# A change to a kernel

A Trainium2 kernel in raw Bass. Each change is traced through the code before it is run; then its result is given, and at the end why.

## The inputs

From the reference program:

~~~python
kernel_name = 'mk_adj_preln_d4_adj_512_2d96b9'
~~~

The reference program's inputs, by name, type and shape:

~~~text
x: float32 [3327, 512]
adj: int32 [3327, 3327]
L0_gnn_W_self: float32 [512, 512]
L0_gnn_b_self: float32 [512]
L0_gnn_W_nb: float32 [512, 512]
L0_gnn_b_nb: float32 [512]
L0_gnn_W_comb: float32 [1024, 512]
L0_gnn_b_comb: float32 [512]
L1_gnn_W: float32 [8, 512, 64]
L1_gnn_a: float32 [8, 128]
L2_gnn_W: float32 [4, 128, 128]
L2_gnn_a: float32 [4, 256]
L3_gnn_W: float32 [512, 512]
L3_gnn_a1: float32 [512]
L3_gnn_a2: float32 [512]
~~~

## The kernel

This version passes the check below. Parts that the changes do not touch are left out, as marked.

~~~python
import concourse.bass as bass
from concourse import mybir
from contextlib import ExitStack
N, D, P = 3327, 512, 128
NT = 26
NEG = -9000000000000000.0
HEADS = [1, 8, 4, 1]
FP32 = mybir.dt.float32
I32 = mybir.dt.int32
ALU = mybir.AluOpType
ACT = mybir.ActivationFunctionType
AX = mybir.AxisListType
class Turns:
    def __init__(self, nc, ctx, name):
        self.sems = {(e, n): ctx.enter_context(nc.semaphore(f"{name}_{e}{n}")) for e in ENGINES for n in (1, 16)}
        self.items = []
        self.last = None
    def turn(self, engine, fn, amount=1):
        item = {"engine": engine, "fn": fn, "amount": amount, "wait": None, "to": None}
        if self.last is not None:
            n = self.last["amount"]
            self.last["to"] = item["wait"] = self.sems[engine, n]
        self.items.append(item)
        self.last = item
    def dma(self, fn):
        self.turn("sync", fn, 16)
    def loop(self, count, body):
        self.turn("sync", None)
        outer, self.items = self.items, []
        start = {"engine": "sync", "fn": None, "amount": 1, "wait": None, "to": None}
        self.items.append(start)
        self.last = start
        body()
        self.turn("sync", None)
        inner, self.items = self.items, outer
        self.items.append({"engine": "loop", "count": count, "items": inner})
        after = {"engine": "sync", "fn": None, "amount": 1, "wait": None, "to": None}
        self.items.append(after)
        self.last = after
    def emit(self, e, name, items=None, i=None):
        for item in self.items if items is None else items:
            if item["engine"] == "loop":
                if any(x["engine"] == name for x in item["items"]):
                    with e.Fori(0, item["count"]) as k:
                        self.emit(e, name, item["items"], k)
                continue
            if item["engine"] != name:
                continue
            if item["wait"] is not None:
                e.wait_ge(item["wait"], 16 if item["wait"] is self.sems[name, 16] else 1)
                e.sem_clear(item["wait"])
            last = item["fn"](e, i) if item["fn"] else None
            if item["to"] is not None:
                if last is None:
                    e.sem_inc(item["to"], 1)
# ... lines 56 to 68 stand in the diff
    def rows(x):
        return x.rearrange("(k p) o -> p k o", p=P)
    def transposed(dst, src):
        for k in range(4):
            def tr(e, i, k=k):
                for c in range(4):
                    last = e.transpose(ps[:, c * P:(c + 1) * P], src[:, c, k * P:(k + 1) * P], ident)
                return last
            T.turn("tensor", tr)
            T.turn("vector", lambda e, i, k=k: e.tensor_copy(dst[:, k, :], ps))
    for which, (w, b, half) in enumerate([("W_nb", "b_nb", 1), ("W_self", "b_self", 0)]):
        T.dma(lambda e, i, w=w: e.dma_start(A, rows(dr[w])))
        T.dma(lambda e, i, half=half: e.dma_start(B, rows(dr["W_comb"][half * D:(half + 1) * D, :])))
        T.dma(lambda e, i, b=b: e.dma_start(g["bcol"], dr[b].rearrange("(k p) -> p k", p=P), allow_slow_non_contiguous=True))
        transposed(C, A)
        for k in range(4):
            def mm(e, i, k=k):
                for c in range(4):
                    last = e.matmul(ps, C[:, c, k * P:(k + 1) * P], B[:, c, :], start=c == 0, stop=c == 3)
# ... lines 88 to 90 left out
        T.dma(lambda e, i, which=which: e.dma_start(dr["PW"][which], A.rearrange("p k o -> p (k o)")))
        def mb(e, i, which=which):
            for c in range(4):
                last = e.matmul(pr[0:1, :], g["bcol"][:, c:c + 1], B[:, c, :],
# ... lines 95 to 97 left out
    T.dma(lambda e, i: e.dma_start(row[0:1, 1, :], dr["b_comb"].rearrange("(a n) -> a n", a=1)))
    T.turn("vector", lambda e, i: e.tensor_tensor(row[0:1, 0, :], pr[0:1, :], row[0:1, 1, :], ALU.add))
    T.dma(lambda e, i: e.dma_start(dr["PB"], row[0:1, 0, :]))
    def scores(l):
        F = D // HEADS[l]
        for s in range(2):
            if l < 3:
                src = dr[f"a{l}"][:, s * F:(s + 1) * F].rearrange("(q h) o -> q h o", q=1)
                dst = row[0:1, 0, :].rearrange("q (h o) -> q h o", o=F)
            else:
                src, dst = dr[f"a3{s}"].rearrange("(q o) -> q o", q=1), row[0:1, 0, :]
            T.dma(lambda e, i, src=src, dst=dst: e.dma_start(dst, src))
            T.turn("tensor", lambda e, i: e.matmul(ps, g["ones"][0:1, :], row[0:1, 0, :], start=True, stop=True))
# ... lines 111 to 117 stand in the diff
        T.dma(lambda e, i, h=h: e.dma_start(A[:, :, h * 64:(h + 1) * 64],
                                            dr["W1"][h].rearrange("(k p) o -> p k o", p=P)))
    scores(1)
    T.dma(lambda e, i: e.dma_start(B[:, :, 0:P], dr["W2"].rearrange("h p o -> p h o")))
    parts = [[(0, 1), (1, -1), (2, -1), (3, -1)], [(1, 1), (0, 1), (3, -1), (2, 1)],
             [(2, 1), (3, 1), (0, 1), (1, -1)], [(3, 1), (2, -1), (1, 1), (0, 1)]]
    for q in range(4):
        for b in range(4):
            c, sign = parts[q][b]
            dst = A[:, b, :].rearrange("p (h q o) -> p h q o", h=4, q=4)[:, :, q, :]
            T.turn("vector", lambda e, i, dst=dst, c=c, sign=sign: e.tensor_scalar(
                dst, B[:, :, c * 32:(c + 1) * 32], float(sign), None, ALU.mult))
    scores(2)
# ... lines 131 to 133 left out
def chain_dense(T, nc, g, dr):
    f = g["f"]
    ident, ps, ps2, ps3 = g["ident"], g["ps"], g["ps2"], g["ps3"]
    WE = g["WE"]
    hT = f(0, 4 * N).rearrange("p (k n) -> p k n", n=N)
    WH = f(13312, 26 * D).rearrange("p (t o) -> p t o", o=D)
    base = 13312 * 2
    DB, U = f(base, N), f(base + 3328, N)
    ADJ = f(base + 6656, N).bitcast(I32)
    V = f(base + 9984, N)
    PT = f(base + 13312, NT * P).rearrange("p (t i) -> p t i", i=P)
# ... lines 145 to 148 left out
    XT, YT, VT, H, HT, BI = (f(b2 + D * k, D) for k in range(6))
    W = f(b2 + 3328, 4 * D).rearrange("p (k o) -> p k o", k=4)
    W2 = f(b2 + 3328 + 4 * D, 4 * D).rearrange("p (k o) -> p k o", k=4)
    st = g["small"]
    WDB = f(x0, 4 * P).rearrange("p (k i) -> p k i", i=P)
# ... lines 154 to 171 left out
    for l in range(4):
        NH, F = HEADS[l], D // HEADS[l]
        T.dma(lambda e, i, l=l: e.dma_start(W.rearrange("p k o -> p (k o)"), dr["PW"][0 if l == 0 else l + 1]))
# ... lines 175 to 179 left out
        def nodes(l=l, NH=NH):
# ... lines 181 to 187 left out
            def tr(e, i):
                for k in range(4):
                    last = e.transpose(ps[:, k * P:(k + 1) * P], H[:, k * P:(k + 1) * P], ident)
# ... lines 191 to 193 left out
            for k in range(4):
                T.dma(lambda e, i, k=k: e.dma_start(dr["HT"][k, :, at(e, i)], HT[:, k * P:(k + 1) * P]))
            def product(w, n, to):
                def mm(e, i):
                    for k in range(4):
                        last = e.matmul(ps[:, 0:n], HT[:, k * P:(k + 1) * P], w(k), start=k == 0, stop=k == 3)
                    return last
                T.turn("tensor", mm)
            product(lambda k: W[:, k, :], D, None)
            T.turn("vector", lambda e, i: e.tensor_copy(YT, ps))
            T.dma(lambda e, i: e.dma_start(dr["WH"][at(e, i), :], YT))
            if l == 0:
                product(lambda k: W2[:, k, :], D, None)
# ... lines 207 to 213 stand in the diff
        for k in range(4):
            T.dma(lambda e, i, k=k: e.dma_start(hT[:, k, :], dr["HT"][k, :, 0:N]))
        T.dma(lambda e, i: e.dma_start(WH[:, 0:NT - 1, :], dr["WH"][0:(NT - 1) * P, :].rearrange("(t p) o -> p t o", p=P)))
        T.dma(lambda e, i: e.dma_start(WH[0:N - (NT - 1) * P, NT - 1, :], dr["WH"][(NT - 1) * P:N, :]))
# ... lines 218 to 224 stand in the diff
                        for k in range(4):
                            last = e.matmul(ps[:, 0:n], WDB[:, k, :], hT[:, k, j:j + n], start=k == 0, stop=k == 3)
                        return last
                    T.turn("tensor", db)
                    T.turn("vector", lambda e, i, j=j, n=n: e.tensor_copy(DB[:, j:j + n], ps[:, 0:n]))
            def rows(l=l, h=h, F=F):
                T.dma(lambda e, i: e.dma_start(ADJ, dr["adj"][at(e, i), :]))
                if l == 0:
                    T.turn("vector", lambda e, i: e.tensor_scalar(U, ADJ, 0.0, None, ALU.is_gt))
                    T.turn("vector", lambda e, i: e.tensor_reduce(st[:, 10:11], U, AX.X, ALU.add))
                    T.turn("vector", lambda e, i: e.tensor_scalar(st[:, 10:11], st[:, 10:11], 1.0, None, ALU.max))
                else:
                    T.dma(lambda e, i: e.dma_start(st[:, 15:16], dr["S"][at(e, i), h:h + 1], allow_slow_non_contiguous=True))
# ... lines 238 to 250 left out
                for c in range(0, NT, 4):
                    js = [(j, min(P, N - j * P)) for j in range(c, min(c + 4, NT))]
                    def tr(e, i, js=js, c=c):
                        for j, n in js:
                            last = e.transpose(ps[0:n, (j - c) * P:(j - c + 1) * P], U[:, j * P:j * P + n], ident)
                        return last
                    T.turn("tensor", tr)
                    full = [j for j, n in js if n == P]
                    T.turn("vector", lambda e, i, c=c, m=len(full): e.tensor_copy(
                        PT[:, c:c + m, :], ps[:, 0:m * P].rearrange("p (t i) -> p t i", i=P)))
                    for j, n in js[len(full):]:
                        T.turn("vector", lambda e, i, j=j, n=n, c=c: e.tensor_copy(
                            PT[0:n, j, :], ps[0:n, (j - c) * P:(j - c + 1) * P]))
                def mm(e, i):
                    for j in range(NT):
                        n = min(P, N - j * P)
                        last = e.matmul(ps2[:, 0:F], PT[0:n, j, :], WH[0:n, j, h * F:(h + 1) * F],
                                        start=j == 0, stop=j == NT - 1)
                    return last
                T.turn("tensor", mm)
                T.turn("vector", lambda e, i: e.tensor_scalar(V[:, 0:F], ps2[:, 0:F], st[:, 12:13], None, ALU.mult))
# ... lines 272 to 277 stand in the diff
def program(nc, ins, out):
    dr = {k: ins[v] for k, v in _W.items()}
    dr.update(x=ins["x"], adj=ins["adj"], out=out)
    with ExitStack() as ctx:
        def scratch(name, shape):
            return nc.dram_tensor(name, shape, FP32, kind="Internal").ap()
        dr["PW"] = scratch("PW", [5, P, 4 * D])
        dr["PB"] = scratch("PB", [1, D])
        dr["XS"] = scratch("XS", [3, N, D])
        dr["Y"] = scratch("Y", [N, D])
        dr["V"] = scratch("V", [N, D])
# ... lines 289 to 297 stand in the diff
        g = {"f": f, "arena_words": words, "ident": misc[:, 0:128], "ones": misc[:, 128:256],
             "WE": misc[:, 256:448].rearrange("p (l k h) -> p l k h", l=3, k=4),
# ... lines 300 to 318 stand in the diff
    import concourse.bacc as _bacc
    from concourse import mybir as _mybir
    from concourse.bass_utils import run_bass_kernel_spmd as _run
    nc = _bacc.Bacc("TRN2", target_bir_lowering=False, num_devices=1)
    arrays, args = {}, {}
    for name in _INS:
        a = _np.ascontiguousarray(inputs[name])
        arrays[f"in_{name}"] = a
        args[name] = nc.dram_tensor(f"in_{name}", a.shape, _mybir.dt.from_np(a.dtype), kind="ExternalInput").ap()
    out = nc.dram_tensor("out_0", (N, D), _mybir.dt.float32, kind="ExternalOutput").ap()
    program(nc, args, out)
    r = _run(nc, [arrays], core_ids=[0])
    return r.results[0]["out_0"]
~~~

## The check

Each version is built for the chip and then run in the instruction-level simulator with its race detector on. The run must end, and the outputs must be finite and agree with the reference within bounds. A version can fail by a data race, a semaphore race, a deadlock, NaN or inf, wrong values, a read of memory that it has not written, or a refusal by the build. The simulator fills memory that was never written with NaN and refuses most reads of bytes that still belong to an earlier tile.

## Change 1, to the kernel above

~~~diff
--- before.py
+++ after.py
@@ -56,13 +56,18 @@
                 else:
                     last.then_inc(item["to"], item["amount"])
 ENGINES = ["sync", "tensor", "vector", "scalar", "gpsimd"]
-def rsqrt_steps(y, var, hv, t):
+def rsqrt_steps(y, var, hv, t, wide=False):
     guess = float(0x5F3759DF - (1 << 30) - (1 << 22))
     yield lambda e: e.tensor_scalar(hv, var, 1e-5, -0.5, ALU.add, ALU.mult)
     yield lambda e: e.tensor_scalar(y.bitcast(I32), hv.bitcast(I32), -0.5, guess, ALU.mult, ALU.add)
     for _ in range(3):
-        yield lambda e: e.tensor_scalar(t, hv, y, y, ALU.mult, ALU.mult)
-        yield lambda e: e.tensor_scalar(y, t, 1.5, y, ALU.add, ALU.mult)
+        if wide:
+            yield lambda e: e.tensor_tensor(t, y, y, ALU.mult)
+            yield lambda e: e.tensor_tensor(t, t, hv, ALU.mult)
+            yield lambda e: e.scalar_tensor_tensor(y, t, 1.5, y, ALU.add, ALU.mult)
+        else:
+            yield lambda e: e.tensor_scalar(t, hv, y, y, ALU.mult, ALU.mult)
+            yield lambda e: e.tensor_scalar(y, t, 1.5, y, ALU.add, ALU.mult)
 def chain_prep(T, nc, g, dr):
     ident, A, B, C, ps = g["ident"], g["wa"], g["wb"], g["wc"], g["ps"]
     WE, row, pr = g["WE"], g["brow"], g["ps2"]
@@ -111,7 +116,7 @@
             for k in range(4):
                 T.turn("vector", lambda e, i, k=k: e.tensor_tensor(C[:, k, :], A[:, k, :], ps, ALU.mult))
             T.turn("vector", lambda e, i, s=s: e.tensor_reduce(
-                WE[:, l - 1, :, s * 8:s * 8 + HEADS[l]],
+                WE[:, l - 1, :, 8 - s * 8:8 - s * 8 + HEADS[l]],
                 C.rearrange("p k (h o) -> p k h o", o=F), AX.X, ALU.add))
         T.dma(lambda e, i: e.dma_start(dr["PW"][l + 1], A.rearrange("p k o -> p (k o)")))
     for h in range(8):
@@ -207,7 +212,7 @@
                 T.turn("vector", lambda e, i: e.tensor_tensor(YT, ps, BI, ALU.add))
                 T.dma(lambda e, i: e.dma_start(dr["V"][at(e, i), :], YT))
             else:
-                product(lambda k: WE[:, l - 1, k, 0:NH], NH, None)
+                product(lambda k: WE[:, l - 1, k, 8:8 + NH], NH, None)
                 T.turn("vector", lambda e, i: e.tensor_copy(st[:, 16:16 + NH], ps[:, 0:NH]))
                 T.dma(lambda e, i: e.dma_start(dr["S"][at(e, i), 0:NH], st[:, 16:16 + NH], allow_slow_non_contiguous=True))
         T.loop(NT, nodes)
@@ -218,7 +223,7 @@
         for h in range(NH):
             if l:
                 T.turn("vector", lambda e, i, l=l, h=h: e.tensor_copy(
-                    WDB, WE[:, l - 1, :, 8 + h:9 + h].broadcast_to([P, 4, P])))
+                    WDB, WE[:, l - 1, :, h:h + 1].broadcast_to([P, 4, P])))
                 for j in range(0, N, D):
                     n = min(D, N - j)
                     def db(e, i, j=j, n=n):
@@ -272,6 +277,597 @@
                 T.dma(lambda e, i: e.dma_start(dr["Y"][at(e, i), h * F:(h + 1) * F], V[:, 0:F]))
             T.loop(NT, rows)
     T.loop(NT, lambda: add_layer(4, dr["out"]))
+BF16 = mybir.dt.bfloat16
+FP16 = mybir.dt.float16
+U8 = mybir.dt.uint8
+U32 = mybir.dt.uint32
+NC = 5
+NK = 16
+SEG = 416
+NSEG = 8
+ROW = 520
+FAR = 4096.0
+class Queues:
+    def __init__(self, nc, ctx):
+        self.nc, self.ctx = nc, ctx
+        self.sem = {e: ctx.enter_context(nc.semaphore(f"q_{e}")) for e in ENGINES[1:]}
+        self.count = dict.fromkeys(self.sem, 0)
+        self.slots = {}
+        self.marks = {}
+        self.items = {e: [] for e in ENGINES}
+    def op(self, engine, fn, key=None):
+        if key is not None:
+            self.count[engine] += 1
+            assert key not in self.marks, key
+            self.marks[key] = (self.sem[engine], self.count[engine])
+        self.items[engine].append((fn, self.sem[engine] if key is not None else None, 1))
+    def dma(self, engine, fn, slot, key):
+        if slot not in self.slots:
+            self.slots[slot] = [self.ctx.enter_context(self.nc.semaphore(f"d_{slot}")), 0]
+        s = self.slots[slot]
+        s[1] += 16
+        self.marks[key] = (s[0], s[1])
+        self.items[engine].append((fn, s[0], 16))
+    def wait(self, engine, *keys):
+        for key in keys:
+            self.items[engine].append((None, key, 0))
+    def emit(self, e, name):
+        met = {}
+        for fn, x, n in self.items[name]:
+            if fn is None:
+                sem, value = self.marks[x]
+                if met.get(id(sem), 0) < value:
+                    met[id(sem)] = value
+                    e.wait_ge(sem, value)
+            else:
+                last = fn(e)
+                if x is not None:
+                    last.then_inc(x, n)
+class Thread:
+    def __init__(self):
+        self.ops = []
+    def __call__(self, fn, *after, key=None, dep=True):
+        self.ops.append((fn, after, key, dep))
+def merged(Q, *threads):
+    threads = [t for t in threads if t.ops]
+    at = sorted(((n + 0.5) / len(t.ops), k, n) for k, t in enumerate(threads) for n in range(len(t.ops)))
+    last = {}
+    for _, k, n in at:
+        fn, after, key, dep = threads[k].ops[n]
+        if dep and n:
+            Q.wait("vector", last[k])
+        Q.wait("vector", *after)
+        last[k] = ("v", Q.count["vector"])
+        Q.op("vector", fn, last[k])
+        if key is not None:
+            Q.marks[key] = Q.marks[last[k]]
+def sparse(Q, nc, g, dr):
+    f, psum = g["f"], g["psum"]
+    ident, WE, SEL = g["ident"], g["WE"], g["sel"]
+    V, S, T, G, SP = "vector", "scalar", "tensor", "gpsimd", "sync"
+    HALF = NSEG * SEG // 2
+    NG = 4
+    at = [0]
+    def take(n, shape=None, dt=None):
+        v = f(at[0], n)
+        at[0] += n
+        if dt is not None:
+            v = v.bitcast(dt)
+        return v if shape is None else v.rearrange(shape[0], **shape[1])
+    X = take(NT * D, ("p (t o) -> p t o", dict(o=D)))
+    Sb = take(NT * 160, ("p (t e) -> p t e", dict(t=NT)), U8)
+    STb = take(NT * 160, ("p (t e) -> p t e", dict(t=NT)), U8)
+    K1 = take(NT * 20, ("p (t c k) -> p t c k", dict(c=NC, k=NK)), U8)
+    WL = [take(4 * D, ("p (k o) -> p k o", dict(k=4))) for _ in range(2)]
+    IDX = take(NT * 6, ("p (t c) -> p t c", dict(c=6)), U32)
+    SM = take(2 * NT * 16, ("p (a t h) -> p a t h", dict(a=2, h=16)))
+    R = take(NT * 18, ("p (t c) -> p t c", dict(c=18)))
+    NEGM = take(NT * NK, ("p (t k) -> p t k", dict(k=NK)))
+    DEG, END, FL, RDEG, HS = take(NT), take(NT), take(NT), take(NT), take(4 * NT, ("p (k t) -> p k t", dict(k=4)))
+    UPPER = take(P)
+    I128, K16, EC, ROWID = take(P), take(NK), take(NC), take(1)
+    hsum, mrow = take(4), take(ROW)
+    small = [take(20) for _ in range(2)]
+    fl = take(4)
+    H = take(D)
+    HT = [take(D, ("p (k i) -> p k i", dict(k=4))) for _ in range(2)]
+    WO = [take(ROW) for _ in range(2)]
+    shared = at[0]
+    ADJ = [take(N + 1) for _ in range(3)]
+    IO = take(HALF // 2, None, FP16)
+    MARK = [take(HALF, None, FP16) for _ in range(2)]
+    CAND, CAND2 = take(64), take(64)
+    VO = take(D)
+    tmp16 = take(NK)
+    kk, colf, z5 = take(NC), take(NC), take(NC)
+    tmp80 = take(NC * NK, ("p (c k) -> p c k", dict(c=NC)))
+    E640, A640, STF = take(640), take(320, None, FP16), take(640)
+    ST6, MV = take(NT * 6, ("p (t c) -> p t c", dict(c=6))), take(NT * 2, ("p (t c) -> p t c", dict(c=2)))
+    RS, NM, HV, TT = take(NT), take(NT), take(NT), take(NT)
+    assert at[0] <= g["arena_words"], at[0]
+    at[0] = shared
+    GB = [take(NC * ROW, ("p (c o) -> p c o", dict(c=NC))) for _ in range(NG)]
+    PG = [take(D) for _ in range(3)]
+    ST32 = take(640)
+    DK = take(NC * NK * 8)
+    EM = take(NK * 8)
+    U5 = take(NC * 8, ("p (c h) -> p c h", dict(c=NC)))
+    P2 = [take(NC * 8, ("p (c h) -> p c h", dict(c=NC))) for _ in range(2)]
+    Y = take(D)
+    VT = [take(D) for _ in range(2)]
+    Y2 = VT[0]
+    rden, u8 = take(8), take(8)
+    assert at[0] <= g["arena_words"], at[0]
+    p_ell, p_q, p_t, p_den, p_small = psum[:, 0, :], psum[:, 1, :], psum[:, 4, :], psum[:, 7, :], psum[:, 7, :]
+    p_num = [psum[:, 2, :], psum[:, 3, :]]
+    p_wh = psum[:, 5:7, :].rearrange("p b o -> p (b o)")
+    def rows(t):
+        return min(P, N - t * P)
+    def parts(t):
+        return [(0, P)] if t < NT - 1 else [(0, 112), (112, rows(t))]
+    def pool(fn, key, *after):
+        if pool.last:
+            Q.wait(G, pool.last)
+        Q.wait(G, *after)
+        Q.op(G, fn, key)
+        pool.last = key
+    pool.last = None
+    def iota(out, pattern, base, mult, key):
+        pool(lambda e: e.iota(out, pattern=pattern, base=base, channel_multiplier=mult,
+                              allow_small_or_imprecise_dtypes=True), key)
+    def pieces(engine, dst, src, t, slot, key):
+        keys = []
+        for q, (a, b) in enumerate(parts(t)):
+            Q.dma(engine, lambda e, a=a, b=b: e.dma_start(dst(a, b), src(a, b)), f"{slot}_{q}", (*key, q))
+            keys.append((*key, q))
+        return keys
+    def done(key, t):
+        return [(*key, q) for q in range(len(parts(t)))]
+    def load_adj(t):
+        if t >= 3:
+            Q.wait(SP, ("mark", t - 3))
+        if t == NT - 1:
+            Q.wait(SP, "adjpad")
+        buf = ADJ[t % 3].bitcast(I32)
+        pieces(SP, lambda a, b: buf[a:b, 0:N], lambda a, b: dr["adj"][t * P + a:t * P + b, :], t, f"adj{t % 3}", ("adj", t))
+    def weights(l, key):
+        slot, which = {0: (0, 0), 10: (1, 1), 1: (0, 2), 2: (1, 3), 3: (0, 4)}[l]
+        Q.dma(SP, lambda e: e.dma_start(WL[slot].rearrange("p k o -> p (k o)"), dr["PW"][which]), f"wl{slot}", key)
+    pool(lambda e: e.memset(X[96:P, NT - 1, :], 0.0), "xpad")
+    for m in range(2):
+        pool(lambda e, m=m: e.memset(MARK[m], 0.0), ("mark0", m))
+    iota(IO, [[1, HALF]], 1, 0, "io")
+    iota(E640, [[1, 640]], 0, 0, "e640")
+    iota(I128, [[1, P]], 1, 0, "i128")
+    iota(K16, [[1, NK]], 0, 0, "k16")
+    iota(EC, [[P, NC]], 0, 1, "ec")
+    iota(ROWID, [[0, 1]], 1, 1, "rowid")
+    pool(lambda e: e.memset(UPPER, 1.0), "upper0")
+    pool(lambda e: e.affine_select(out=UPPER, in_=UPPER, compare_op=ALU.is_gt, fill=0.0, base=0,
+                                   pattern=[[1, P]], channel_multiplier=-1), "upper")
+    pool(lambda e: e.memset(mrow, 0.0), "mrow0")
+    pool(lambda e: e.memset(SM.rearrange("p a t h -> p (a t h)"), 0.0), "sm0")
+    load_adj(0)
+    Q.dma(SP, lambda e: e.dma_start(X[:, 0:13, :], dr["x"][0:13 * P, :].rearrange("(t p) o -> p t o", p=P)), "xa", "xa")
+    load_adj(1)
+    Q.dma(SP, lambda e: e.dma_start(X[:, 13:25, :], dr["x"][13 * P:25 * P, :].rearrange("(t p) o -> p t o", p=P)), "xb", "xb")
+    Q.wait(SP, "xpad")
+    pieces(SP, lambda a, b: X[a:b, NT - 1, :], lambda a, b: dr["x"][(NT - 1) * P + a:(NT - 1) * P + b, :], NT - 1, "xc", ("xc",))
+    load_adj(2)
+    weights(0, ("w", 0))
+    weights(10, ("w", 10))
+    Q.wait(SP, "mrow0")
+    Q.dma(SP, lambda e: e.dma_start(dr["T"][0][N:N + 1, :], mrow[0:1, 0:D]), "zero", "zero")
+    Q.dma(SP, lambda e: e.dma_start(g["brow"][0:1, 0, :], dr["PB"]), "bias", "bias")
+    norm = Thread()
+    for t in range(NT):
+        norm(lambda e, t=t: e.bn_stats(ST6[:, t, :], X[:, t, :]),
+             *(["xa"] if t == 0 else ["xb"] if t == 13 else done(("xc",), t) + ["xpad"] if t == NT - 1 else []), dep=False)
+    for t in range(NT):
+        norm(lambda e, t=t: e.bn_aggr(MV[:, t, :], ST6[:, t, :]), dep=t == 0)
+    for fn in rsqrt_steps(RS, MV[:, :, 1], HV, TT, True):
+        norm(fn)
+    norm(lambda e: e.scalar_tensor_tensor(NM, MV[:, :, 0], -1.0, RS, ALU.mult, ALU.mult), key="ln0")
+    merged(Q, norm)
+    def node_h(t, m, scale, bias, *after):
+        n = rows(t)
+        Q.wait(S, *after)
+        if m:
+            Q.wait(S, ("tr", m - 1))
+        Q.op(S, lambda e: e.activation(H[0:n, :], X[0:n, t, :], ACT.Relu, bias=bias[0:n, :], scale=scale[0:n, :]), ("h", m))
+    def node_tr(t, m):
+        n = rows(t)
+        Q.wait(T, ("h", m))
+        if m:
+            Q.wait(T, ("ht", m - 1))
+        for k in range(4):
+            Q.op(T, lambda e, k=k: e.transpose(p_t[:, k * P:k * P + n], H[0:n, k * P:(k + 1) * P], ident[0:n, 0:n]),
+                 ("tr", m) if k == 3 else None)
+    def node_ht(t, m, sums):
+        n = rows(t)
+        ht = HT[m % 2]
+        Q.wait(S, ("tr", m))
+        if m >= 2:
+            Q.wait(S, ("proj", m - 2))
+        if sums:
+            for k in range(4):
+                Q.op(S, lambda e, k=k: e.activation(ht[:, k, 0:n], p_t[:, k * P:k * P + n], ACT.Copy,
+                                                    accum_out=HS[:, k, t:t + 1]), ("ht", m) if k == 3 else None)
+        else:
+            Q.op(S, lambda e: e.activation(ht[:, :, 0:n], p_t.rearrange("p (k i) -> p k i", k=4)[:, :, 0:n], ACT.Copy),
+                 ("ht", m))
+    def mark(t):
+        Q.wait(S, *done(("adj", t), t), ("mark0", t % 2))
+        if t >= 2:
+            Q.wait(S, ("scan", t - 2))
+        Q.op(S, lambda e: e.activation(MARK[t % 2][:, 0:N], ADJ[t % 3].bitcast(I32)[:, 0:N], ACT.Sign), ("mark", t))
+    def scan(t):
+        v = Thread()
+        mk = MARK[t % 2]
+        v(lambda e: e.tensor_tensor(mk.rearrange("p (a n) -> p a n", a=2), mk.rearrange("p (a n) -> p a n", a=2),
+                                    IO.unsqueeze(1).broadcast_to([P, 2, HALF]), ALU.mult), ("mark", t), "io")
+        for s in range(NSEG):
+            v(lambda e, s=s: e.max(CAND[:, s * 8:s * 8 + 8], mk[:, s * SEG:(s + 1) * SEG]), dep=s == 0,
+              key=("scan", t) if s == NSEG - 1 else None)
+        r = R[:, t, :]
+        v(lambda e: e.tensor_scalar(CAND2[:, 32:64], CAND[:, 32:64], 0.0, float(HALF), ALU.is_gt, ALU.mult))
+        v(lambda e: e.tensor_reduce(FL[:, t:t + 1], CAND.rearrange("p (s k) -> p s k", k=8)[:, :, 7], AX.X, ALU.max), dep=False)
+        v(lambda e: e.tensor_tensor(CAND[:, 32:64], CAND[:, 32:64], CAND2[:, 32:64], ALU.add))
+        v(lambda e: e.max(r[:, 0:8], CAND))
+        v(lambda e: e.match_replace(CAND2, r[:, 0:8], CAND, 0.0))
+        v(lambda e: e.max(r[:, 8:16], CAND2))
+        v(lambda e: e.tensor_scalar(tmp16, r[:, 0:16], 0.0, 0.0, ALU.is_gt, ALU.add, accum_out=DEG[:, t:t + 1]))
+        v(lambda e: e.tensor_scalar(tmp16[:, 0:1], DEG[:, t:t + 1], 0.0, float(N + 1), ALU.is_equal, ALU.mult))
+        v(lambda e: e.tensor_scalar(DEG[:, t:t + 1], DEG[:, t:t + 1], 1.0, None, ALU.max), key=("deg", t))
+        v(lambda e: e.tensor_tensor(r[:, 0:1], r[:, 0:1], tmp16[:, 0:1], ALU.add), dep=False)
+        v(lambda e: e.tensor_copy(r[:, 17:18], ROWID), "rowid", dep=False)
+        v(lambda e: e.tensor_scalar(NEGM[:, t, :], K16, DEG[:, t:t + 1], -1e30, ALU.is_ge, ALU.mult), "k16", dep=False,
+          key=("r", t))
+        return v
+    def off(t):
+        Q.wait(T, ("deg", t), "upper")
+        if t:
+            Q.wait(T, ("end", t - 1))
+        Q.op(T, lambda e: e.matmul(p_small[:, 0:1], UPPER, DEG[:, t:t + 1], start=True, stop=True), ("off", t))
+    def lists(t):
+        v = Thread()
+        r = R[:, t, :]
+        v(lambda e: e.tensor_copy(r[:, 16:17], p_small[:, 0:1]), ("off", t), ("r", t))
+        v(lambda e: e.tensor_tensor(END[:, t:t + 1], DEG[:, t:t + 1], p_small[:, 0:1], ALU.add), key=("end", t), dep=False)
+        v(lambda e: e.tensor_scalar(A640, E640, r[:, 16:17], None, ALU.is_ge), "e640")
+        v(lambda e: e.scalar_tensor_tensor(STF, E640, END[:, t:t + 1], A640, ALU.is_lt, ALU.mult),
+          *([("stb", t - 1), ("edges", t - 1)] if t else []), key=("stf", t))
+        pe = p_q[:, 0:NC * 18].rearrange("p (c k) -> p c k", k=18)
+        v(lambda e: e.tensor_tensor(kk, EC, pe[:, :, 16], ALU.subtract), ("edges", t), "ec")
+        v(lambda e: e.tensor_tensor(K1[:, t, :, :], K16.unsqueeze(1).broadcast_to([P, NC, NK]),
+                                    kk.unsqueeze(2).broadcast_to([P, NC, NK]), ALU.is_equal))
+        v(lambda e: e.tensor_tensor(Sb[:, t, :].rearrange("p (c i) -> p c i", c=NC), I128.unsqueeze(1).broadcast_to([P, NC, P]),
+                                    pe[:, :, 17:18].broadcast_to([P, NC, P]), ALU.is_equal), "i128", dep=False)
+        v(lambda e: e.tensor_tensor(tmp80, K1[:, t, :, :], pe[:, :, 0:NK], ALU.mult), key=("sb", t))
+        v(lambda e: e.tensor_reduce(colf, tmp80, AX.X, ALU.add))
+        v(lambda e: e.tensor_scalar(z5, colf, 0.0, FAR, ALU.is_equal, ALU.mult))
+        v(lambda e: e.scalar_tensor_tensor(IDX[:, t, 0:NC], colf, -1.0, z5, ALU.add, ALU.add), key=("idx", t))
+        return v
+    def edges(t):
+        Q.wait(T, ("stf", t))
+        if t:
+            Q.wait(T, ("sb", t - 1))
+        for c in range(NC):
+            Q.op(T, lambda e, c=c: e.matmul(p_q[:, c * 18:(c + 1) * 18], STF[:, c * P:(c + 1) * P], R[:, t, :], start=True, stop=True),
+                 ("edges", t) if c == NC - 1 else None)
+    def stb(t):
+        Q.wait(S, ("stf", t))
+        Q.op(S, lambda e: e.activation(STb[:, t, :], STF, ACT.Copy), ("stb", t))
+    def own(t, which):
+        n = rows(t)
+        key = ("pa", "pb")[which]
+        Q.wait(T, ("ht", t), ("w", 10 * which), "bias")
+        if t:
+            Q.wait(T, (("wo", "vo")[which], t - 1))
+        dst = p_num[which]
+        for k in range(4):
+            last = k == 3 and which == 0
+            Q.op(T, lambda e, k=k, last=last: e.matmul(dst[0:n, :], HT[t % 2][:, k, 0:n], WL[which][:, k, :], start=k == 0,
+                                                       stop=last), (key, t) if last else None)
+        if which:
+            Q.op(T, lambda e: e.matmul(dst[0:n, :], g["ones"][0:1, 0:n], g["brow"][0:1, 0, :], start=False, stop=True), (key, t))
+            Q.marks["proj", t] = Q.marks[key, t]
+    def own_out(t, which):
+        n = rows(t)
+        buf = VO if which else WO[0]
+        dst = p_num[which]
+        name = ("tout", "vout")[which]
+        Q.wait(S, (("pa", "pb")[which], t))
+        if t:
+            Q.wait(S, *done((name, 0, t - 1), t - 1))
+        Q.op(S, lambda e: e.activation(buf[0:n, 0:D], dst[0:n, :], ACT.Copy), (("wo", "vo")[which], t))
+        Q.wait(SP, (("wo", "vo")[which], t))
+        to = dr["V"] if which else dr["T"][0]
+        pieces(SP, lambda a, b: to[t * P + a:t * P + b, :], lambda a, b: buf[a:b, 0:D], t, name, (name, 0, t))
+    mark(0)
+    for t in range(NT + 1):
+        if t < NT:
+            if t == 0:
+                node_h(0, 0, RS[:, 0:1], NM[:, 0:1], "ln0")
+                node_tr(0, 0)
+                node_ht(0, 0, False)
+            if t + 1 < NT:
+                mark(t + 1)
+                if t + 1 == NT - 4:
+                    pool(lambda e: e.memset(ADJ[(NT - 1) % 3][96:P, :], 0.0), "adjpad", ("mark", NT - 4))
+                node_h(t + 1, t + 1, RS[:, t + 1:t + 2], NM[:, t + 1:t + 2], "ln0")
+            own(t, 0)
+        if t:
+            edges(t - 1)
+        if t < NT:
+            if t + 1 < NT:
+                node_tr(t + 1, t + 1)
+            own(t, 1)
+            off(t)
+        merged(Q, *([scan(t)] if t < NT else []), *([lists(t - 1)] if t else []))
+        if t:
+            stb(t - 1)
+        if t < NT:
+            if t + 3 < NT:
+                load_adj(t + 3)
+            if t + 1 < NT:
+                node_ht(t + 1, t + 1, False)
+            own_out(t, 0)
+            own_out(t, 1)
+    end = Thread()
+    end(lambda e: e.tensor_reduce(fl[:, 0:1], FL, AX.X, ALU.max), ("idx", NT - 1))
+    end(lambda e: e.tensor_reduce(fl[:, 1:2], R[:, :, 15], AX.X, ALU.max), dep=False)
+    end(lambda e: e.tensor_reduce(fl[:, 2:3], END, AX.X, ALU.max), dep=False)
+    end(lambda e: e.reciprocal(RDEG, DEG), dep=False)
+    end(lambda e: e.tensor_scalar(fl[:, 2:3], fl[:, 2:3], float(NC * P), None, ALU.is_gt))
+    end(lambda e: e.tensor_reduce(fl[:, 3:4], fl[:, 0:3], AX.X, ALU.max), key="fl")
+    Q.wait(T, "fl", ("end", NT - 1))
+    Q.op(T, lambda e: e.matmul(p_small[:, 0:1], g["ones"], fl[:, 3:4], start=True, stop=True), "flag0")
+    end(lambda e: e.tensor_scalar(g["flag"], p_small[:, 0:1], 0.5, None, ALU.is_gt), "flag0", key="flag")
+    merged(Q, end)
+    for s in range(NG):
+        pool(lambda e, s=s: e.memset(GB[s].rearrange("p c o -> p (c o)"), 0.0), ("g0", s), "flag", ("stb", NT - 1),
+             ("vo", NT - 1), *done(("vout", 0, NT - 1), NT - 1))
+    pool(lambda e: e.memset(VT[(NT - 1) % 2][96:P, :], 0.0), "vpad")
+    def layer(l):
+        NH, F = HEADS[l], D // HEADS[l]
+        width = ROW if l else D
+        par = l % 2
+        if l < 3:
+            Q.wait(SP, ("mean", l - 1) if l >= 1 else ("proj", NT - 1), ("proj", NT - 1))
+            weights(l + 1, ("w", l + 1))
+        def gather(t):
+            i, s = l * NT + t, t % NG
+            if t == 0:
+                Q.wait(G, *[k for u in range(NT) for k in done(("tout", l, u), u)], ("meanout", l) if l else "zero",
+                       *[("g0", u) for u in range(NG)], ("idx", NT - 1))
+            if t >= NG:
+                Q.wait(G, ("pg", i - NG))
+            elif l:
+                Q.wait(G, *[("pg", l * NT - u) for u in range(1, NG + 1)])
+            for c in range(NC):
+                Q.dma(G, lambda e, c=c: e.indirect_dma_start(
+                    GB[s][:, c, 0:width], None, dr["T"][l],
+                    bass.IndirectOffsetOnAxis(ap=IDX[:, t, c:c + 1], axis=0), bounds_check=N, oob_is_err=False),
+                    f"g{s}{c}", ("g", i, c))
+        def sel(t):
+            i = l * NT + t
+            if i >= 3:
+                Q.wait(S, ("num", i - 3))
+            Q.op(S, lambda e: e.activation(SEL[:, i % 3, :], Sb[:, t, :], ACT.Copy), ("sel", i))
+        def st32(t):
+            i = l * NT + t
+            if i == NT:
+                Q.wait(S, ("g0", 0))
+            if i > NT:
+                Q.wait(S, ("sme", i - 1))
+            Q.op(S, lambda e: e.activation(ST32, STb[:, t, :], ACT.Copy), ("st32", i))
+        def scores(t):
+            v = Thread()
+            i, s = l * NT + t, t % NG
+            d = GB[s][:, :, D:D + NH]
+            dk = DK[:, 0:NC * NK * NH].rearrange("p (c k h) -> p c k h", c=NC, k=NK)
+            v(lambda e: e.tensor_tensor(dk, K1[:, t, :, :].unsqueeze(3).broadcast_to([P, NC, NK, NH]),
+                                        d.unsqueeze(2).broadcast_to([P, NC, NK, NH]), ALU.mult),
+              *[("g", i, c) for c in range(NC)], *([("ell", i - 1)] if i > NT else []), key=("dk", i))
+            em = EM[:, 0:NK * NH].rearrange("p (k h) -> p k h", k=NK)
+            v(lambda e: e.tensor_tensor(em, p_ell[:, 0:NK * NH].rearrange("p (k h) -> p k h", k=NK),
+                                        NEGM[:, t, :].unsqueeze(2).broadcast_to([P, NK, NH]), ALU.add), ("ell", i), key=("em", i))
+            v(lambda e: e.tensor_reduce(u8[:, 0:NH], EM[:, 0:NK * NH].rearrange("p (k h) -> p h k", k=NK), AX.X, ALU.max))
+            sm = SM[:, par, t, :]
+            v(lambda e: e.tensor_tensor(u8[:, 0:NH], u8[:, 0:NH], sm[:, 0:NH], ALU.add), ("sm", l, t), "sm0")
+            v(lambda e: e.scalar_tensor_tensor(sm[:, 8:8 + NH], u8[:, 0:NH], 0.2, u8[:, 0:NH], ALU.mult, ALU.max), key=("m8", i))
+            pq = p_q[:, 0:NC * 16].rearrange("p (c h) -> p c h", h=16)
+            v(lambda e: e.tensor_tensor(U5[:, :, 0:NH], d, pq[:, :, 0:NH], ALU.add), ("sme", i),
+              *([("exp", i - 1)] if i > NT else []))
+            v(lambda e: e.scalar_tensor_tensor(U5[:, :, 0:NH], U5[:, :, 0:NH], 0.2, U5[:, :, 0:NH], ALU.mult, ALU.max))
+            v(lambda e: e.tensor_tensor(U5[:, :, 0:NH], U5[:, :, 0:NH], pq[:, :, 8:8 + NH], ALU.subtract), key=("u5", i))
+            return v
+        def ell(t):
+            i = l * NT + t
+            Q.wait(T, ("dk", i), ("sel", i), *([("em", i - 1)] if i > NT else []))
+            for c in range(NC):
+                Q.op(T, lambda e, c=c: e.matmul(p_ell[:, 0:NK * NH], SEL[:, i % 3, c * P:(c + 1) * P],
+                                                DK[:, c * NK * NH:(c + 1) * NK * NH],
+                                                start=c == 0, stop=c == NC - 1), ("ell", i) if c == NC - 1 else None)
+        def to_edges(t):
+            i = l * NT + t
+            Q.wait(T, ("m8", i), ("st32", i), *([("u5", i - 1)] if i > NT else []))
+            for c in range(NC):
+                Q.op(T, lambda e, c=c: e.matmul(p_q[:, c * 16:(c + 1) * 16], ST32[:, c * P:(c + 1) * P], SM[:, par, t, :],
+                                                start=True, stop=True), ("sme", i) if c == NC - 1 else None)
+        def exp(t):
+            i = l * NT + t
+            Q.wait(S, ("u5", i), *([("num", i - 2)] if i >= NT + 2 else []))
+            Q.op(S, lambda e: e.activation(P2[i % 2][:, :, 0:NH], U5[:, :, 0:NH], ACT.Exp), ("exp", i))
+        def weigh(t):
+            v = Thread()
+            i, s = l * NT + t, t % NG
+            p5 = P2[i % 2]
+            v(lambda e: e.tensor_scalar(p5[:, :, 0:NH], p5[:, :, 0:NH], 1.0, None, ALU.min), ("exp", i), key=("p", i))
+            for c in range(NC):
+                j = i * NC + c
+                v(lambda e, c=c, j=j: e.tensor_tensor(
+                    PG[j % 3].rearrange("p (h o) -> p h o", h=NH), GB[s][:, c, 0:D].rearrange("p (h o) -> p h o", h=NH),
+                    p5[:, c, 0:NH].unsqueeze(2).broadcast_to([P, NH, F]), ALU.mult),
+                    *([("used", j - 3)] if j - 3 >= NT * NC else []), key=("pgc", j), dep=c == 0)
+            return v
+        def sums(t, c0, c1):
+            i, s = l * NT + t, t % NG
+            num = p_num[i % 2]
+            if c0 == 0:
+                Q.wait(T, ("sel", i), *([("y", i - 2)] if i >= 2 else []))
+            for c in range(c0, c1):
+                j = i * NC + c
+                Q.wait(T, ("pgc", j) if l else ("g", i, c))
+                rhs = PG[j % 3] if l else GB[s][:, c, 0:D]
+                Q.op(T, lambda e, c=c, rhs=rhs: e.matmul(num, SEL[:, i % 3, c * P:(c + 1) * P], rhs, start=c == 0, stop=c == NC - 1),
+                     ("used", j))
+            if c1 < NC:
+                return
+            if l:
+                Q.wait(T, ("p", i), *([("rden", i - 1)] if i > NT else []))
+                for c in range(NC):
+                    Q.op(T, lambda e, c=c: e.matmul(p_den[:, 0:NH], SEL[:, i % 3, c * P:(c + 1) * P], P2[i % 2][:, c, 0:NH],
+                                                    start=c == 0, stop=c == NC - 1), ("num", i) if c == NC - 1 else None)
+            else:
+                Q.marks["num", i] = Q.marks["pg", i] = Q.marks["used", i * NC + NC - 1]
+        def finish(t):
+            v = Thread()
+            i = l * NT + t
+            num = p_num[i % 2]
+            x = X[:, t, :]
+            if l == 0:
+                v(lambda e: e.scalar_tensor_tensor(Y, num, RDEG[:, t:t + 1], VT[t % 2], ALU.mult, ALU.add),
+                  ("num", i), *done(("vin", t), t), key=("y", i))
+                v(lambda e: e.scalar_tensor_tensor(x, Y, 0.0, x, ALU.max, ALU.add))
+            else:
+                v(lambda e: e.tensor_scalar(rden[:, 0:NH], p_den[:, 0:NH], 1e-30, None, ALU.max), ("num", i), key=("rden", i))
+                v(lambda e: e.reciprocal(rden[:, 0:NH], rden[:, 0:NH]))
+                if l == 3:
+                    out = VT[t % 2]
+                    v(lambda e: e.scalar_tensor_tensor(out, num, rden[:, 0:1], x, ALU.mult, ALU.add),
+                      *(done(("out", t - 2), t - 2) if t >= 2 else []), key=("y", i))
+                    return v
+                v(lambda e: e.tensor_tensor(Y.rearrange("p (h o) -> p h o", h=NH), num.rearrange("p (h o) -> p h o", h=NH),
+                                            rden[:, 0:NH].unsqueeze(2).broadcast_to([P, NH, F]), ALU.mult), key=("y", i))
+                if l == 2:
+                    v(lambda e: e.tensor_scalar(Y2, Y, 0.0, None, ALU.min), key=("mn", i))
+                    v(lambda e: e.scalar_tensor_tensor(Y, Y, 0.0, x, ALU.max, ALU.add))
+                    v(lambda e: e.scalar_tensor_tensor(x, Y2, -1.0, Y, ALU.add, ALU.add), ("elu", i))
+                else:
+                    v(lambda e: e.tensor_tensor(x, x, Y, ALU.add))
+            m = i + NT
+            st = small[m % 2]
+            v(lambda e: e.bn_stats(st[:, 0:6], x))
+            v(lambda e: e.bn_aggr(st[:, 6:8], st[:, 0:6]))
+            for k, fn in enumerate(rsqrt_steps(st[:, 8:9], st[:, 7:8], st[:, 13:14], st[:, 14:15], False)):
+                v(fn, *([("h", m - 2)] if k == 1 else []))
+            v(lambda e: e.scalar_tensor_tensor(st[:, 9:10], st[:, 6:7], -1.0, st[:, 8:9], ALU.mult, ALU.mult), key=("ln", m))
+            return v
+        def finish_out(t):
+            i = l * NT + t
+            if l == 3:
+                out = VT[t % 2]
+                Q.wait(SP, ("y", i))
+                pieces(SP, lambda a, b: dr["out"][t * P + a:t * P + b, :], lambda a, b: out[a:b, :], t, f"out{t % 2}", ("out", t))
+                return
+            m = i + NT
+            node_h(t, m, small[m % 2][:, 8:9], small[m % 2][:, 9:10], ("ln", m))
+        def products(t):
+            n = rows(t)
+            m = (l + 1) * NT + t
+            w, ht = WL[l % 2], HT[m % 2]
+            Q.wait(T, ("ht", m), ("w", l + 1), ("wo", m - 1))
+            for k in range(4):
+                Q.op(T, lambda e, k=k: e.matmul(p_wh[0:n, 0:D], ht[:, k, 0:n], w[:, k, :], start=k == 0, stop=k == 3))
+            for k in range(4):
+                Q.op(T, lambda e, k=k: e.matmul(p_wh[0:n, D:D + 16], ht[:, k, 0:n], WE[:, l, k, :], start=k == 0, stop=k == 3),
+                     ("proj", m) if k == 3 else None)
+        def products_out(t):
+            n = rows(t)
+            m = (l + 1) * NT + t
+            buf = WO[t % 2]
+            Q.wait(S, ("proj", m))
+            if t >= 2:
+                Q.wait(S, *done(("tout", l + 1, t - 2), t - 2))
+            else:
+                Q.wait(S, *[k for u in (NT - 2, NT - 1) for k in done(("tout", l, u), u)])
+            Q.op(S, lambda e: e.activation(buf[0:n, :], p_wh[0:n, 0:ROW], ACT.Copy), ("wo1", m))
+            Q.op(S, lambda e: e.activation(SM[0:n, (l + 1) % 2, t, 0:8], p_wh[0:n, ROW:ROW + 8], ACT.Copy), ("wo", m))
+            Q.marks["sm", l + 1, t] = Q.marks["wo", m]
+            Q.wait(SP, ("wo1", m))
+            pieces(SP, lambda a, b: dr["T"][l + 1][t * P + a:t * P + b, :], lambda a, b: buf[a:b, :], t, f"to{t % 2}", ("tout", l + 1, t))
+        def load_v(t):
+            if t >= 2:
+                Q.wait(SP, ("y", t - 2))
+            else:
+                Q.wait(SP, "vpad", *[k for u in range(NT) for k in done(("vout", 0, u), u)])
+            pieces(SP, lambda a, b: VT[t % 2][a:b, :], lambda a, b: dr["V"][t * P + a:t * P + b, :], t, f"v{t % 2}", ("vin", t))
+        more = l < 3
+        ahead = 2
+        for t in range(ahead):
+            gather(t)
+        sel(0)
+        if l:
+            st32(0)
+        if l == 0:
+            load_v(0)
+        for r in range(NT + 4):
+            on = lambda d: 0 <= r - d < NT
+            if more and on(3):
+                node_tr(r - 3, (l + 1) * NT + r - 3)
+            if l and on(0):
+                ell(r)
+            if on(1):
+                sums(r - 1, 0, 2)
+            if l and on(0):
+                to_edges(r)
+            if more and on(3):
+                products(r - 3)
+            if on(1):
+                sums(r - 1, 2, NC)
+            merged(Q, *([scores(r)] if l and on(0) else []), *([weigh(r - 1)] if l and on(1) else []),
+                   *([finish(r - 2)] if on(2) else []))
+            if l and on(1):
+                Q.marks["pg", l * NT + r - 1] = Q.marks["pgc", (l * NT + r - 1) * NC + NC - 1]
+            if r + 1 < NT:
+                sel(r + 1)
+            if more and on(3):
+                node_ht(r - 3, (l + 1) * NT + r - 3, True)
+                products_out(r - 3)
+            if l == 2 and on(2):
+                i = l * NT + r - 2
+                Q.wait(S, ("mn", i))
+                Q.op(S, lambda e: e.activation(Y2, Y2, ACT.Exp), ("elu", i))
+            if l and on(0):
+                exp(r)
+                if r + 1 < NT:
+                    st32(r + 1)
+            if on(2):
+                finish_out(r - 2)
+            if l == 0 and r + 1 < NT:
+                load_v(r + 1)
+            if r + ahead < NT:
+                gather(r + ahead)
+        if more:
+            m = (l + 1) * NT + NT - 1
+            v = Thread()
+            v(lambda e: e.tensor_reduce(hsum, HS, AX.X, ALU.add), ("ht", m))
+            v(lambda e: e.tensor_scalar(hsum, hsum, 1.0 / N, None, ALU.mult), key=("hsum", l))
+            merged(Q, v)
+            Q.wait(T, ("hsum", l))
+            for k in range(4):
+                Q.op(T, lambda e, k=k: e.matmul(p_t[0:1, :], hsum[:, k:k + 1], WL[l % 2][:, k, :], start=k == 0, stop=k == 3),
+                     ("mean", l) if k == 3 else None)
+            Q.wait(S, ("mean", l), *([("meanout", l)] if l else ["zero"]))
+            Q.op(S, lambda e: e.activation(mrow[0:1, 0:D], p_t[0:1, :], ACT.Copy), ("mrow", l))
+            Q.wait(T, ("mrow", l))
+            Q.wait(SP, ("mrow", l))
+            Q.dma(SP, lambda e: e.dma_start(dr["T"][l + 1][N:N + 1, :], mrow[0:1, :]), "meanout", ("meanout", l + 1))
+    for l in range(4):
+        layer(l)
+    Q.wait(SP, *[k for t in (NT - 2, NT - 1) for k in done(("out", t), t)])
 _W = {"W_self": "L0_gnn_W_self", "b_self": "L0_gnn_b_self", "W_nb": "L0_gnn_W_nb", "b_nb": "L0_gnn_b_nb",
       "W_comb": "L0_gnn_W_comb", "b_comb": "L0_gnn_b_comb", "W1": "L1_gnn_W", "a1": "L1_gnn_a",
       "W2": "L2_gnn_W", "a2": "L2_gnn_a", "W3": "L3_gnn_W", "a30": "L3_gnn_a1", "a31": "L3_gnn_a2"}
@@ -289,9 +885,12 @@
         dr["WH"] = scratch("WH", [N, D])
         dr["HT"] = scratch("HT", [4, P, N])
         dr["S"] = scratch("S", [N, 8])
-        words = 44000
+        dr["T"] = [scratch(f"T{l}", [N + 1, ROW if l else D]) for l in range(4)]
+        words = 49700
         arena = ctx.enter_context(nc.sbuf_tensor("arena", [P, words], FP32))
-        misc = ctx.enter_context(nc.sbuf_tensor("misc", [P, 1024 + 3 * 64 + 512], FP32))
+        misc = ctx.enter_context(nc.sbuf_tensor("misc", [P, 1536], FP32))
+        sel = ctx.enter_context(nc.sbuf_tensor("sel", [P, 3, 640], FP32))
+        flag = ctx.enter_context(nc.sbuf_tensor("flag", [P, 1], I32))
         psum = ctx.enter_context(nc.psum_tensor("psum", [P, 8, D], FP32))
         def f(o, n):
             return arena[:, o:o + n]
@@ -300,19 +899,31 @@
              "bcol": misc[:, 448:452], "small": misc[:, 460:500],
              "brow": misc[:, 512:1536].rearrange("p (a n) -> p a n", a=2),
              "wa": f(0, 2048).rearrange("p (k o) -> p k o", k=4), "wb": f(2048, 2048).rearrange("p (k o) -> p k o", k=4),
-             "wc": f(4096, 2048).rearrange("p (k o) -> p k o", k=4),
+             "wc": f(4096, 2048).rearrange("p (k o) -> p k o", k=4), "flag": flag[:, :], "psum": psum, "sel": sel,
              "ps": psum[:, 0, :], "ps2": psum[:, 1, :], "ps3": psum[:, 2, :]}
-        T = Turns(nc, ctx, "turn")
+        def run(name, emit):
+            with nc.Block(name) as block:
+                for engine, on in zip(ENGINES, (block.sync, block.tensor, block.vector, block.scalar, block.gpsimd)):
+                    on(lambda e, engine=engine: emit(e, engine))
+        T = Turns(nc, ctx, "prep")
         T.turn("gpsimd", lambda e, i: e.memset(g["ident"], 0.0))
         T.turn("gpsimd", lambda e, i: e.memset(g["ones"], 1.0))
+        T.turn("gpsimd", lambda e, i: e.memset(misc[:, 256:448], 0.0))
         T.turn("gpsimd", lambda e, i: e.affine_select(out=g["ident"], in_=g["ident"], compare_op=ALU.not_equal,
                                                       fill=1.0, base=0, pattern=[[-1, P]], channel_multiplier=1))
         chain_prep(T, nc, g, dr)
-        chain_dense(T, nc, g, dr)
-        block = ctx.enter_context(nc.Block())
-        for name in ENGINES:
-            {"sync": block.sync, "tensor": block.tensor, "vector": block.vector, "scalar": block.scalar, "gpsimd": block.gpsimd}[name](
-                lambda e, name=name: T.emit(e, name))
+        T.turn("sync", None)
+        run("prep", T.emit)
+        Q = Queues(nc, ctx)
+        sparse(Q, nc, g, dr)
+        run("edges", Q.emit)
+        Dn = Turns(nc, ctx, "dense")
+        chain_dense(Dn, nc, g, dr)
+        def fallback(e, name):
+            full = e.value_load(g["flag"][0:1, 0:1], min_val=0, max_val=1)
+            with e.If(full.eq(1)):
+                Dn.emit(e, name)
+        run("dense", fallback)
 _INS = ["x", "adj", *_W.values()]
 def kernel(**inputs):
     import numpy as _np
~~~

### Trace

1. Hunks in order.
- `rsqrt_steps` gains a `wide` form for whole columns.
- `scores` swaps the halves of `WE`: s=0 goes to columns 8..15, s=1 to 0..7. `product` and `WDB` in the dense chain follow.
- New `Queues`, `Thread`, `merged` and `sparse`: an arena layout, PSUM banks 0 to 7, one counting semaphore per compute engine, one per DMA slot, indirect gathers on gpsimd, four `layer` calls.
- `program`: scratch `T`, `words` 49700, tensors `sel` and `flag`, `WE` cleared, three blocks, the dense chain under `If(full.eq(1))`.

2. Is the `WE` swap consistent? s=0 (self) is now read at `WE[:, l - 1, k, 8:8 + NH]` and s=1 at `h:h + 1`. In `products`, columns 0..7 land in the gathered row (`0:ROW`, ROW=520) and 8..15 in `SM`. `scores` takes the neighbour part from `GB[s][:, :, D:D + NH]` and adds the self part from `sm[:, 0:NH]`. Unused head columns are zero through the new memset of `misc[:, 256:448]`. Consistent.

3. Space in bytes: arena 49700*4 = 198800, misc 6144, sel 7680, flag 4, in all 212628. The Trainium skill's SBUF page gives about 208 KiB usable, roughly 212,800, so about 200 bytes remain. Inside the arena, `shared` is 31750 words; the first layout ends at 48557 and the second at 46766, both under 49700. The asserts hold.

4. Phase A, queue cycles? In trip t the tensor queue holds own(t,0), edges(t-1), node_tr(t+1), own(t,1), off(t). Vector holds scan(t) merged with lists(t-1); scalar holds mark(t+1), node_h(t+1), stb(t-1), node_ht(t+1), and the two own_out. edges(t-1) needs stf(t-1), which needs off(t-1) and stb(t-2), both from trip t-1. scan(t) needs mark(t), queued in trip t-1. node_ht(t+1) needs tr(t+1), behind edges(t-1), which vector can reach. Trips 0, 1, 12 and 25 show no cycle.

5. Are the last tile's bytes written? Rows are 127, moved as 112 and 15. `ADJ[(NT - 1) % 3][96:P, :]` is cleared after mark 22, the last reader of buffer 1, and load_adj(25) waits `adjpad`. `X[96:P, NT - 1, :]` is cleared and the load waits `xpad`. Partition 127 is therefore zero, and its degree is raised to 1 with index N, a row written through `zero` or `meanout`.

6. Reuse of the shared arena: the `GB` memsets wait `flag`, `stb`, `vo` and `vout` of tile 25. `flag` follows every vector operation and, through flag0, every edges matmul. VO lies inside the later `VT`, and `load_v` waits `vpad` plus every `vout`. Unused gather rows keep a finite memset value or an older row: colf=0 gives index 4095, above `bounds_check=N`. Nothing is left unwritten.

7. Layers: gather(t) waits `("pg", i - NG)`, or at a layer's start the last four. Buffer s is thus free, and weigh's last product comes after scores on the same vector queue. `p_num[i % 2]` waits y(i-2); `p_den` waits rden(i-1); `p_wh` waits wo(m-1). These bank handovers are covered.

8. Can the merged vector order and the tensor order lock in layer 1? In a middle round r, scores has 8 operations, weigh 6 and finish 15, placed at (n+0.5)/length. em at 0.1875 needs ell(r), which needs dk at 0.0625. pgc c=0 and c=1 stand at 0.25 and 0.417. m8 is at 0.5625, and U5 at 0.6875 needs to_edges(r), behind sums(r-1, 0, 2), whose inputs are already issued. pgc c=3 at 0.75 needs `used` of c=0, available. finish needs only num(r-2) and, in its rsqrt, h(m-2). Scalar's products_out(r-3) waits proj, but vector does not wait on scalar behind it in that round. Layer 1 advances.

9. Does layer 2 keep that property? Its finish has an extra wait: `scalar_tensor_tensor(x, Y2, -1.0, Y, ALU.add, ALU.add), ("elu", i))`. The operations are rden, reciprocal, Y, mn, Y, x, bn_stats, bn_aggr, eight rsqrt steps and the last one: 17. The waiting one is index 5, at 5.5/17 = 0.324.
Vector order near it, for r=3: weigh c=0 at 0.25, scores' reduce at 0.3125, then the elu wait at 0.324. Only afterwards come weigh c=1 at 0.417, sm add at 0.4375 and m8 at 0.5625.

10. Who raises elu(i) in round 3, for tile 1? The scalar operation `e.activation(Y2, Y2, ACT.Exp), ("elu", i)` is queued after `node_ht(r - 3, ...)` and `products_out(r - 3)`, since `more` is true for l=2 and on(3) holds from r=3. products_out opens with `Q.wait(S, ("proj", m))`, m = 3*26+0 = 78. So scalar cannot reach elu before proj(78).

11. Who raises proj(78)? The tensor queue of round 3 is node_tr(0), ell(3), sums(2, 0, 2), to_edges(3), products(0), sums(2, 2, 5). sums(2, 0, 2) takes c=0, then executes `Q.wait(T, ("pgc", j) ...)` for c=1, which vector issues at 0.417, behind its blocked wait at 0.324. to_edges(3) would need m8 at 0.5625 as well. products(0) stands behind both in a queue whose waits are taken in order.
The ring closes: vector waits elu, scalar waits proj, tensor waits pgc c=1, vector must issue pgc c=1.

12. Can an escape exist? `emit` drops a wait only when a value at least as large was already waited for on the same engine; proj(78), pgc and elu are each newer than any earlier wait there. Rounds 0 to 2 have on(3) false, so scalar reaches elu for tile 0 in round 2 without a proj wait. Round 3 is the first with both. The branch on `flag` comes only in the later block, so input data do not avoid it.

13. Remaining places: `wide` steps have equal [P, 26] shapes. Weight slots are reloaded after `("mean", l - 1)` or the last proj. The dense chain's body is partly left out, but it runs after the stalled block.

14. Weighing: no earlier race or illegal operand was found in the printed lines; the space margin is narrow but positive. The three-engine wait in round 3 of layer 2 is certain on every schedule, as each queue is in order. The forecast is a hang in the "edges" block.

Verdict before the run: it deadlocks (chance of passing: 4 in 100).

### Result

The version failed with a data race.

~~~text
RaceCondition: Single-core race (core 0)
READ(arena) without proper synchronization with prior op WRITE(arena) which is DVE instruction #149, but this READ is only synchronized with DVE instructions through #148.
Prior Instruction I-5293 : DVE TensorScalarPtr wait:S[q_vector]>=81 out=[dt.float32@arena_set+28120:[[49700, 128], [1, 1]]] in=[dt.float32@arena_set+28120:[[49700, 128], [1, 1]], 1] op0=AluOpType.max reverse0=False op1=AluOpType.bypass reverse1=False apply_transpose=False is_tensor_scalar_addr=False is_scalar_tensor_tensor=False is_tensor_tensor_scan=False negate_second_output=False  update:S[q_vector]++1
Current Instruction I-5297 : DVE TensorScalarPtr out=[dt.float32@arena_set+27704:[[49700, 128], [1, 16]]] in=[dt.float32@arena_set+28584:[[49700, 128], [1, 16]], dt.float32@arena_set+28120:[[49700, 128], [1, 1]], -1000000000000000000000000000000] op0=AluOpType.is_ge reverse0=False op1=AluOpType.mult reverse1=False apply_transpose=False is_tensor_scalar_addr=False is_scalar_tensor_tensor=False is_tensor_tensor_scan=False negate_second_output=False  update:S[q_vector]++1
~~~

## Trying a fix

DVE instruction #149 (I-5293, `wait:S[q_vector]>=81`) writes `arena_set+28120`, which is `DEG[:, 0:1]`; I-5297 fills `NEGM` at 27704 and reads it, synchronized only through #148. In `scan(0)`, 64 `norm` operations precede, so the `ALU.max` on `DEG` is the 82nd count. Two `dep=False` operations follow, then the `NEGM` line, also `dep=False`, waiting for `"k16"` alone. That `dep=False` set the race off; queue order does not complete the write. The reader must wait for 82: `("deg", t)` names exactly that writer. Other printed `dep=False` uses read only values already waited for. The ring of steps 9 to 11 is a separate fault, still ahead. `elu` must be raised before scalar waits for `proj`, so its block moves above `node_ht`.

~~~diff
--- before.py
+++ after.py
@@ -522,5 +522,5 @@
         v(lambda e: e.tensor_tensor(r[:, 0:1], r[:, 0:1], tmp16[:, 0:1], ALU.add), dep=False)
         v(lambda e: e.tensor_copy(r[:, 17:18], ROWID), "rowid", dep=False)
-        v(lambda e: e.tensor_scalar(NEGM[:, t, :], K16, DEG[:, t:t + 1], -1e30, ALU.is_ge, ALU.mult), "k16", dep=False,
+        v(lambda e: e.tensor_scalar(NEGM[:, t, :], K16, DEG[:, t:t + 1], -1e30, ALU.is_ge, ALU.mult), "k16", ("deg", t), dep=False,
           key=("r", t))
         return v
@@ -834,11 +834,11 @@
             if r + 1 < NT:
                 sel(r + 1)
-            if more and on(3):
-                node_ht(r - 3, (l + 1) * NT + r - 3, True)
-                products_out(r - 3)
             if l == 2 and on(2):
                 i = l * NT + r - 2
                 Q.wait(S, ("mn", i))
                 Q.op(S, lambda e: e.activation(Y2, Y2, ACT.Exp), ("elu", i))
+            if more and on(3):
+                node_ht(r - 3, (l + 1) * NT + r - 3, True)
+                products_out(r - 3)
             if l and on(0):
                 exp(r)
~~~

The new wait is on an earlier vector count, so it cannot lock. In round 3 of layer 2, `mn` stands at 0.206 and needs only `ell(3)` and older work; scalar then raises `elu`, vector issues the product of c=1, and tensor reaches `products(0)`. No space or semaphore is added. What remains is a further race behind the first, in the cross-engine handovers or the unprinted dense lines. The recount found none, so passing is more likely than not. Chance of passing: 77 in 100.

The patched version passed the check.

The run ended with no race reported and no hang, with both hunks together (not run on a chip); the first was not tested alone, so the ring rests on the recount. The first adds just the missing wait, though "The reader must wait for 82" is too strict: a later vector count serves too. In layer 2 `node_ht` now also stands behind the `mn` wait, more order than the ring asks: only `products_out` waits for the `proj` of its own round, while `node_ht` waits for the one two tiles back.

## Why change 1 failed

The deciding rule comes from the message: order in the DVE queue does not cover a read after write; a wait on a count that includes the write does. Before the change every vector operation was a turn in `Turns`, waiting for the turn in front.

The Trainium skill's VectorE page also calls such a `[P,1]` scalar read stale, but measured that one intervening DVE op removes it. Two stand here in tile 0, the tile reported, so on that measurement only the checker objects to this pair. In later tiles `lists` is merged in: its `IDX` operation stands between the write of `DEG` and the `NEGM` line and waits for a count past that write, so the pair is already covered there.

For the second fault, a wait in an in-order queue holds everything behind it, so the operation that frees another engine has to stand ahead of any wait that cannot be met until that engine is freed.

The trace in hindsight. No step visited the `dep=False` marks. Step 4 covered `scan` only for queue cycles, and step 14 was wrong both in "no earlier race", which no step had checked for these operations, and in its forecast of a hang. Reading `if dep and n:` and listing, for each `dep=False` operation, its operands against the last count waited for would have shown it: the add needs `tmp16`, already covered by the max's wait; the `NEGM` line needs `DEG`, covered by nothing in tile 0.

Step 14 also ranked the hang first, although tile 0's scan runs long before layer 2.

Steps 9 to 11 recount correctly. That ring follows from the printed code but was never run: the race stopped the simulation first, and the patched version, which passed, no longer has it.

To carry over. Where a scheduler lets an operation skip its same-engine wait, check each skipped operation's inputs, per-partition scalars included, against the last semaphore count that engine has actually waited for. Do this before ranking a later hang first.
